# Transformer block with top-2 routed low-rank layers and QK-normed causal attention

A Trainium2 kernel in raw Bass, and a series of changes to it. Each change is traced through the code, then its result is given.

The kernel takes 4096 tokens in eight chunks of four 128-row tiles: layer norm and a routed low-rank layer with residual, a second norm and causal attention with normalized queries and keys, then a third norm and a second routed layer. A build-time list, ORDER, interleaves stages of several chunks, and the queues walk it, each taking its own part of a stage. PE transposes and multiplies into PSUM banks; the vector and scalar queues empty the banks; pool builds constants, squares and masks; sync moves split query and key parts through DRAM. Counting semaphores order the queues, among them const, sums_ok, W_IN[k], parts_out and a Pass object's ready and read counts. A bound on the scores decides whether a general pass, which computes row maxima, runs first.

## The inputs

The reference program's inputs, by name, type and shape:

~~~text
L0_attn_x: float32 [1, 4096, 256]
L0_attn_Wk: float32 [256, 256]
L0_attn_Wq: float32 [256, 256]
L0_attn_Wv: float32 [256, 256]
L0_attn_Wo: float32 [256, 256]
L0_attn_bo: float32 [256]
L0_attn_kln_g: float32 [16]
L0_attn_kln_b: float32 [16]
L0_attn_qln_g: float32 [16]
L0_attn_qln_b: float32 [16]
L0_ffn_base_W: float32 [256, 256]
L0_ffn_base_b: float32 [256]
L0_ffn_shared_A: float32 [16, 256]
L0_ffn_shared_B: float32 [256, 16]
L0_ffn_routed_A: float32 [6, 16, 256]
L0_ffn_routed_B: float32 [6, 256, 16]
L0_ffn_router_W: float32 [6, 256]
L0_ffn_router_b: float32 [6]
~~~

## The kernel

This version passes the check below. Parts that the changes do not touch are left out, as marked.

~~~python
import concourse.bass as bass
from concourse import mybir
from contextlib import ExitStack
import math
F32 = mybir.dt.float32
F16 = mybir.dt.float16
BF16 = mybir.dt.bfloat16
I32 = mybir.dt.int32
ALU = mybir.AluOpType
ACTF = mybir.ActivationFunctionType
AX = mybir.AxisListType
T, D = 4096, 256
P = 128
NT = T // P
NH, HS = 16, 16
NE, R = 6, 16
NR = (NE + 1) * R
NA = NR + NE
EPS = 1e-5
CH = 512
NC = T // CH
TC = CH // P
GH = 4
NG = NH // GH
VL = HS + 1
HR = 64
PARTS = (0, 0, 1), (0, 1, 0)
SH = 3 * HS
SHIFT = 256.0
NEG = -1e30
SAFE = 60.0
SCALE = float(D) ** -0.25
SLOTS = 3
RING = 5
XS = 4
ACC, SIDE = 6, 7
START_BANKS = (7, 5, 4, 3)
NW = 7
BLOCKS = (0, 2, 1, 3)
FETCH = 8 * 16
FLAG_STEPS = 7
MAGIC = float(0x5F3759DF)
# ... lines 43 to 61 left out
UNITS, BATCHES = attention_units()
NU = len(UNITS)
BATCH_OF = {u: b for b, batch in enumerate(BATCHES) for u in batch[2]}
UNIT0 = [min(u for u in range(NU) if UNITS[u][0] == c) for c in range(NC)] + [NU]
GROUP_UNITS = {(c, g): [u for u in range(NU) if UNITS[u][:2] == (c, g)] for c in range(NC) for g in range(NG)}
MASKED = [sum(UNITS[v][3] is not None for v in range(u + 1)) for u in range(NU)]
GROUP_END = {b: NG * batch[0] + batch[1] for b, batch in enumerate(BATCHES) if batch[5]}
LAST_BATCH = {k: b for b, k in GROUP_END.items()}
def front(f, ln, c):
    for k in range(3):
        yield 1.7, f"moments{ln}", (c, k)
    for a in range(2):
        yield 0.8, f"scale{ln}", (c, a)
    for a in range(2):
        yield 1.5, f"turn{ln}", (c, a)
    yield 2, f"inner{f}", c
    for k in range(6):
        yield 1.2, f"route{f}", (c, k)
    yield 1.5, f"weigh{f}", c
    yield 1.5, f"turnin{f}", c
    for a in range(2):
        yield 2.5, f"outer{f}", (c, a)
def prepare(c):
    for k in range(3):
        yield 1.7, "moments1", (c, k)
    for a in range(2):
        yield 0.8, "scale1", (c, a)
    for a in range(2):
        yield 1.5, "turn1", (c, a)
    yield 0, "addbo", c
    if c == 0:
        yield 0, "balance", 0
    tiles = range(TC * c, TC * (c + 1))
    for n in tiles:
        yield 1.8, "qk", n
        if n > tiles[0]:
            yield 0.7, "squares", n - 1
        yield 0.3, "square", n
    yield 1.8, "value", (c, 0)
    yield 0.7, "squares", tiles[-1]
    for k in range(3):
        yield 1.3, "roots", (c, k)
    yield 1.8, "value", (c, 1)
    for n in tiles:
        yield 0.7, "norm", n
    for b in BLOCKS:
        yield 2.5, "heads", (c, b)
def tail(c):
    for stage in ("turnout", "projout"):
        for a in range(2):
            yield 1.5, stage, (c, a)
    yield from front(1, 2, c)
    yield 0, "load", c + XS
def spread(items, first, last):
    items = list(items)
    total = sum(w for w, _, _ in items)
    at, steps = 0.0, {}
    for w, stage, n in items:
        steps.setdefault(first + int(at / total * max(last - first, 1)), []).append((stage, n))
        at += w
    return steps
def startup():
    after = {("scale0", (0, 1)): [("sizes", 0)], ("turn0", (0, 1)): [("weight", 0)], ("route0", (0, 5)): [("weight", 1), ("weight", 2)],
             ("turnin0", 0): [("sizes", 1)], ("outer0", (0, 1)): [("weight", 3), ("weight", 4), ("weight", 5), ("weight", 6)]}
    for _, stage, n in front(0, 0, 0):
        yield stage, n
        yield from after.get((stage, n), [])
def together(*lists):
    steps = [spread(items, 0, 400) for items in lists]
    for k in range(401):
        for s in steps:
            yield from s.get(k, [])
def schedule():
    yield from startup()
    for stage, n in together(prepare(0), front(0, 0, 1)):
        yield stage, n
        if stage == "heads" and n[1] in (2, 3):
            for g in range(2):
                yield "fetch", (0, 2 * (n[1] - 2) + g)
    yield "scores", 0
    yield "scores", 1
    side = {}
    for c in range(NC):
        lists = []
        if c + 1 < NC:
            lists.append(spread(prepare(c + 1), UNIT0[c], max(UNIT0[c + 1] - 12, UNIT0[c] + 6)))
        if c + 2 < NC:
            lists.append(spread(front(0, 0, c + 2), UNIT0[c], UNIT0[c + 1] - 2))
        if c >= 1:
            lists.append(spread(tail(c - 1), UNIT0[c] + 4, UNIT0[c + 1] - 1))
# ... lines 152 to 155 left out
    def scores(u):
        yield "scores", u
        c, g = UNITS[u][:2]
        if u == GROUP_UNITS[c, g][-1]:
            scored.add((c, g))
    def fetch_ready():
        while fetches and (fetches[0][0] - 1, fetches[0][1]) in scored and (fetches[0][0], fetches[0][1] // 2) in split:
            yield "fetch", fetches.pop(0)
# ... lines 164 to 195 left out
ORDER = list(schedule())
def general_order(c):
    if c == 0:
        yield from startup()
    else:
        for _, stage, n in front(0, 0, c):
            yield stage, n
    for _, stage, n in prepare(c):
        yield stage, n
BANK_STAGES = ("sizes", "turn0", "turn1", "turn2", "inner0", "inner1", "turnin0", "turnin1", "outer0", "outer1", "qk", "value", "heads",
               "divide", "turnout", "projout")
SPLIT_STAGES = ("turn0", "turn1", "turn2", "turnin0", "turnin1", "turnout")
def on_scalar(stage, n):
    if stage == "turn0":
        return n[0] <= 3
    if stage == "turnin0":
        return n <= 3
    if stage in ("turn1", "value"):
        return n[0] <= 2
    return stage == "qk" and n // TC <= 2
class Step:
    def __init__(self, sem):
        self.sem, self.n = sem, 0
    def up(self):
        self.n += 1
        return self.sem, 1
    def at(self):
        return self.sem, self.n
class Pass:
    def __init__(self, name, semaphore, order, banks, scalar, x, x_in):
        def s(q):
            return semaphore(f"{name}_{q}")
# ... lines 228 to 253 left out
def heads(t_):
    return t_.rearrange("p (h c) -> p h c", c=HS)
def build(nc, ap, out, always_general=False):
    ctx = ExitStack()
    with ctx:
        def sb(name, shape, dt=F32):
            return ctx.enter_context(nc.sbuf_tensor(name, shape, dt))
        def semaphore(name):
            return ctx.enter_context(nc.semaphore(name))
        parts_d = nc.dram_tensor("parts_d", [2, 2, NH * HS, T], F16, kind="Internal").ap()
        shift_d = nc.dram_tensor("shift_d", [2, NH, T], F16, kind="Internal").ap()
        gains_d = nc.dram_tensor("gains_d", [4, P], F32, kind="Internal").ap()
# ... lines 266 to 330 left out
        ip = [sb(f"ip{f}", [P, TC, NE], I32) for f in range(2)]
        wt = [sb(f"wt{f}", [P, TC, NE + 1]) for f in range(2)]
        gt, eq = ([sb(f"{q}{f}", [P, TC, NE, NE], BF16) for f in range(2)] for q in ("gt", "eq"))
        r3 = [sb(f"r3{f}", [P, 4, TC]) for f in range(2)]
        ss = sb("ss", [P, TC, 2 * NH])
        inv = sb("inv", [P, TC, 2 * NH])
        tmp = sb("tmp", [P, TC, 2 * NH])
        den = sb("den", [P, TC, GH])
        ps = ctx.enter_context(nc.psum_tensor("ps", [P, 8 * CH], F32))
        def bank(b, n=1):
            return ps[:, b * CH:(b + n) * CH]
        x_in = [semaphore(f"x_in{c}") for c in range(NC)]
        out_done = [semaphore(f"out_done{c}") for c in range(NC)]
        W_IN = [semaphore(f"w_in{k}") for k in range(NW)]
        W_NEED = [48, 16, 16 * (NE + 3), 16, 16, 16, 16]
        gains_in, rows_in, vec_in, gains_out = (semaphore(q) for q in ("gains_in", "rows_in", "vec_in", "gains_out"))
        sums_zero, sums_ok = semaphore("sums_zero"), semaphore("sums_ok")
        ones_in, shift_in = semaphore("ones_in"), semaphore("shift_in")
        const, zeroed, bnd, bnd_root = (semaphore(q) for q in ("const", "zeroed", "bnd", "bnd_root"))
        gen_in, gen_mm, gen_max, gen_tr, gen_copy, gen_out = (semaphore(q) for q in (
            "gen_in", "gen_mm", "gen_max", "gen_tr", "gen_copy", "gen_out"))
        s_ok, exp_ok, mask_ok, pv, acc_read, bo_ok = (semaphore(q) for q in ("s_ok", "exp_ok", "mask_ok", "pv", "acc_read", "bo_ok"))
        def x_main(c):
            return x_all[:, c % XS, :, :]
        main = Pass("m", semaphore, ORDER, START_BANKS, on_scalar, x_main, lambda c: (x_in[c], 16))
        gen = Pass("g", semaphore, [q for c in range(NC) for q in general_order(c)], (SIDE,), lambda *_: False, lambda c: xg,
                   lambda c: (gen_in, 16 * (c + 1)))
        out_v = out[0].rearrange("(n p) d -> p n d", p=P)
        x_v = ap["x"][0].rearrange("(n p) d -> p n d", p=P)
        NCONST = 20
        gen_parts = {}
        GEN = {n: [(h, k, j0) for h in range(NH) for k, j0 in enumerate(range(0, (n + 1) * P, 4 * CH))] for n in range(NT)}
        GEN_AT = [sum(len(GEN[m]) for m in range(n)) for n in range(NT + 1)]
        block = ctx.enter_context(nc.Block())
        def weigh(e, K, f, c):
            e.wait_ge(K.wt_ok[f], c + 1)
            e.wait_ge(*K.done[f"inner{f}", c])
            e.tensor_copy(h4[f][:, :, NR:NR + 1], power[0][:, 6:7].unsqueeze(1).broadcast_to([P, TC, 1])).then_inc(K.hw_ok[f], 1)
            e.tensor_tensor(h4[f][:, :, 0:NR].rearrange("p n (e r) -> p n e r", r=R), h4[f][:, :, 0:NR].rearrange("p n (e r) -> p n e r", r=R),
                            wt[f][:, :, :].unsqueeze(3).broadcast_to([P, TC, NE + 1, R]), ALU.mult).then_inc(K.hw_ok[f], 1)
        def square(e, K, n):
            if n >= 1:
                e.wait_ge(K.ss_ok, n)
            if n >= TC and n % TC == 0:
                e.wait_ge(K.high_ok, n)
                e.wait_ge(K.low_ok, n)
            e.wait_ge(*K.done["qk", n])
            e.tensor_tensor(sq[:, :], qn[:, n % TC, :], qn[:, n % TC, :], ALU.mult).then_inc(K.sq_ok, 1)
        def low(e, K, c, b):
            k = TC * c + BLOCKS.index(b)
            e.wait_ge(K.high_ok, k + 1)
            e.tensor_tensor(split[:, 1, b, :], qT[k % 2][:, :], split[:, 0, b, :], ALU.subtract).then_inc(K.low_ok, 1)
        def weight_blocks(k):
            if k == 0:
                return [(raw_a[0:NA, ib * P:(ib + 1) * P], NA, P, ib * NA) for ib in range(2)]
            if k == 2:
                return [(raw_b[:, ob, :], P, NR + 1, ob * P) for ob in range(2)]
            return [(wraw[:, k, ob, ib * P:(ib + 1) * P], P, P, ib * D + ob * P) for ib in range(2) for ob in range(2)]
        def weight_target(k, part):
            b = bank(k % 3)
            if k == 0:
                return aT[:, part, :, :], b[:, 0:2 * NA].rearrange("p (a c) -> p a c", a=2)
            if k == 2:
                return bT[0:NR + 1, part, :], b[0:NR + 1, 0:D]
            dst = {1: baseT[:, part, :, :], 3: qkT[:, part, :, 0:D], 4: qkT[:, part, :, D:2 * D], 5: vT[:, part, :, :], 6: woT[:, part, :, :]}[k]
            return dst, b.rearrange("p (a c) -> p a c", a=2)
        def moved(stage, n, b, part=0):
            if stage in ("turn0", "turn1", "turn2", "turnout"):
                c, a = n
                i = {"turn0": 0, "turn1": 1, "turn2": 2, "turnout": 2}[stage]
                return xnT[i][:, part, :, a * D:(a + 1) * D], bank(b).rearrange("p (b t) -> p b t", b=2)
            if stage in ("turnin0", "turnin1"):
                return hT[int(stage[-1])][:, part, :], bank(b)[0:NR + 1, :]
            if stage == "qk":
                return qn[:, n % TC, :], bank(b)
            c, a = n
            n0 = c * TC + 2 * a
            return vf[:, n0:n0 + 2, :, 0:HS], bank(b).rearrange("p (n h c) -> p n h c", n=2, c=HS)
        @block.sync
        def _(sp):
            def load_x(c):
                sp.dma_start(x_main(c), x_v[:, c * TC:(c + 1) * TC, :]).then_inc(x_in[c], 16)
            def write_parts(K, c, b):
                k, t = TC * c + BLOCKS.index(b), slice(c * CH, (c + 1) * CH)
                sp.wait_ge(K.low_ok, k + 1)
                sp.dma_start(parts_d[:, b // 2, b % 2 * P:(b % 2 + 1) * P, t].rearrange("s p t -> p s t"), split[:, :, b, :]).then_inc(K.parts_out[b], 16)
                if b >= 2:
                    sp.wait_ge(K.parts_out[b], 16 * (c + 1))
                    rows = parts_d[:, 1, b % 2 * P:(b % 2 + 1) * P, t].rearrange("s (p e d) t -> s e d p t", p=4, e=2)
                    for e in range(2):
                        for i, s in enumerate(PARTS[1]):
                            sp.dma_start(keys[HR * e + HS * i:HR * e + HS * (i + 1), b % 2 * 4:b % 2 * 4 + 4, t], rows[s, e]).then_inc(K.k_in[c][b % 2], 16)
            def fetch(K, c, g):
                t = slice(c * CH, (c + 1) * CH)
                if K is main and c >= 1:
                    sp.wait_ge(s_ok, GROUP_UNITS[c - 1, g][-1] + 1)
                sp.wait_ge(K.parts_out[g // 2], 16 * (c + 1))
                rows = parts_d[:, 0, g * GH * HS:(g + 1) * GH * HS, t].rearrange("s (p e d) t -> s e d p t", p=2, e=2)
                shifts = shift_d[:, g * GH:(g + 1) * GH, t].rearrange("s (p e) t -> e s p t", e=2)
                for e in range(2):
                    for i, s in enumerate(PARTS[0]):
                        sp.dma_start(queries[HR * e + HS * i:HR * e + HS * (i + 1), 2 * g:2 * g + 2, :], rows[s, e]).then_inc(K.q_in[g], 16)
                    sp.dma_start(queries[HR * e + SH:HR * e + SH + 2, 2 * g:2 * g + 2, :], shifts[e]).then_inc(K.q_in[g], 16)
            half = lambda w: w.rearrange("(b p) e -> p b e", p=P)
            load_x(0)
# ... lines 436 to 443 left out
            for i, name in enumerate(["qln_g", "qln_b", "kln_g", "kln_b"]):
                sp.dma_start(gains_d[i].rearrange("(h n) -> h n", n=HS), ap[name].partition_broadcast(P // HS)).then_inc(gains_out, 16)
            sp.dma_start(bo[:, :], ap["bo"].partition_broadcast(P)).then_inc(vec_in, 16)
            sp.wait_ge(const, NCONST)
            for e in range(2):
                sp.dma_start(keys[HR * e + SH:HR * e + SH + 2, :, :].rearrange("r p (k t) -> r (p k) t", t=CH),
                             ones.unsqueeze(1).broadcast_to([2, NH // 2 * NC, CH])).then_inc(ones_in, 16)
            for i in range(2):
                sp.dma_start(shift_d.rearrange("r h t -> (r h) t")[:, i * T // 2:(i + 1) * T // 2], zeros).then_inc(shift_in, 16)
            sp.wait_ge(gains_out, 64)
            for i in range(4):
                sp.dma_start(gains[:, i:i + 1], gains_d[i].rearrange("(a n) -> a n", n=1)).then_inc(gains_in, 16)
            load_x(2)
            load_x(3)
            sp.wait_ge(bnd, FLAG_STEPS)
            value = sp.value_load(flag[0:1, 0:1], min_val=0, max_val=1)
            with sp.If(value == 0):
                sp.wait_ge(shift_in, 32)
                sp.wait_ge(ones_in, 32)
                for c in range(NC):
                    if c >= 1:
                        sp.wait_ge(gen_max, GEN_AT[TC * c])
                    else:
                        for k in range(NW):
                            sp.wait_ge(W_IN[k], W_NEED[k])
                    sp.dma_start(xg, x_v[:, c * TC:(c + 1) * TC, :]).then_inc(gen_in, 16)
                    for b in BLOCKS:
# ... lines 471 to 495 left out
        def _(pool):
            def select(o, k, pattern, cm, op, fill):
                pool.memset(o, 0.0).then_inc(const, 1)
                pool.wait_ge(const, 2 * k + 1)
                pool.affine_select(out=o, in_=o, compare_op=op, fill=fill, base=0, pattern=pattern,
                                   channel_multiplier=cm).then_inc(const, 1)
            select(ident[:, :], 0, [[-1, P]], 1, ALU.not_equal, 1.0)
            select(identh[:, :], 1, [[-1, P]], 1, ALU.not_equal, 1.0)
            select(identb[:, :], 2, [[-1, P]], 1, ALU.not_equal, 1.0)
            select(maskN[:, :], 3, [[-1, P]], 1, ALU.is_ge, NEG)
            select(tri[:, :, :], 4, [[-1, NE], [1, NE]], 0, ALU.is_ge, 1.0)
            pool.memset(ones_sq, 1.0).then_inc(const, 1)
            pool.memset(centring, -1.0 / HS).then_inc(const, 1)
            per_head = centring.rearrange("p (h c) -> p h c", c=HS)
            pool.wait_ge(const, 12)
            pool.affine_select(out=per_head, in_=per_head, compare_op=ALU.is_ge, fill=0.0, base=0, pattern=[[-HS, P // HS], [0, HS]],
                               channel_multiplier=1).then_inc(const, 1)
            pool.wait_ge(const, 13)
            pool.affine_select(out=per_head, in_=per_head, compare_op=ALU.is_ge, fill=0.0, base=HS - 1, pattern=[[HS, P // HS], [0, HS]],
                               channel_multiplier=-1).then_inc(const, 1)
            pool.wait_ge(const, 14)
            pool.affine_select(out=centring, in_=centring, compare_op=ALU.not_equal, fill=1.0 - 1.0 / HS, base=0, pattern=[[-1, P]],
                               channel_multiplier=1).then_inc(const, 1)
            for f in range(2):
                pool.memset(wt[f][:, :, 0:1], 1.0).then_inc(const, 1)
            pool.memset(oT[0:2, 0:CH // 2].bitcast(F16), SHIFT).then_inc(const, 1)
            pool.memset(att[:, :, :], 0.0).then_inc(const, 1)
            pool.memset(vf[:, :, :, HS:HS + 1], 1.0).then_inc(const, 1)
            for stage, n in ORDER:
                if stage == "weigh0":
                    weigh(pool, main, 0, n)
                elif stage == "weigh1":
                    weigh(pool, main, 1, n)
                elif stage == "square":
                    square(pool, main, n)
                elif stage == "addbo":
                    pool.wait_ge(vec_in, 32)
                    pool.wait_ge(main.xn_ok[1], 2 * (n + 1))
                    pool.tensor_tensor(x_main(n), x_main(n), bo[:, :].unsqueeze(1).broadcast_to([P, TC, D]), ALU.add).then_inc(bo_ok, 1)
                elif stage == "heads":
                    low(pool, main, *n)
                elif stage == "mask":
                    tiles = probs[:, n % RING, :].rearrange("p (k t) -> p k t", t=P)
                    pool.wait_ge(exp_ok, n + 1)
                    for part in UNITS[n][3]:
                        m = pool.affine_select(out=tiles[:, part, :], in_=tiles[:, part, :], compare_op=ALU.is_ge, fill=0.0, base=0,
                                               pattern=[[0, len(range(8)[part])], [1, P]], channel_multiplier=-1)
                    m.then_inc(mask_ok, 1)
        @block.scalar
        def _(act):
            half = lambda w: w.rearrange("(b p) r -> p b r", p=P)
            for i, name in enumerate(["qln_g", "qln_b", "kln_g", "kln_b"]):
                act.dma_start(gain_rows[:, i, :], ap[name].rearrange("(a n) -> a n", a=1)).then_inc(rows_in, 16)
            act.dma_start(raw_b[:, :, 0:R], half(ap["shared_B"])).then_inc(W_IN[2], 16)
            for e_ in range(NE):
                act.dma_start(raw_b[:, :, R + e_ * R:R + (e_ + 1) * R], half(ap["routed_B"][e_])).then_inc(W_IN[2], 16)
            for b in range(2):
                act.dma_start(raw_b[:, b, NR:NR + 1], ap["base_b"][b * P:(b + 1) * P].rearrange("(a n) -> a n", n=1)).then_inc(W_IN[2], 16)
            act.wait_ge(bnd, 3)
            act.activation(bound[:, 8:12], bound[:, 4:8], ACTF.Sqrt, bias=0.0, scale=1.0).then_inc(bnd_root, 1)
            act.wait_ge(sums_zero, 1)
            for k in range(NW):
                raw = raw_a[0:NA, :] if k == 0 else raw_b if k == 2 else wraw[:, k, :, :]
                rows = NA if k == 0 else P
                col = k if k < 3 else k + 1
                scrap = sq[0:rows, 0:D] if k == 0 else sq[:, 0:2 * (NR + 1)].rearrange("p (a c) -> p a c", a=2) if k == 2 else sq[:, :].rearrange("p (a c) -> p a c", a=2)
                if k >= 1:
                    act.wait_ge(sums_ok, k)
                act.wait_ge(W_IN[k], W_NEED[k])
                act.activation(scrap, raw, ACTF.Square, bias=0.0, scale=1.0, accum_out=sums[0:rows, col:col + 1]).then_inc(sums_ok, 1)
            for stage, n in ORDER:
                if stage == "weight":
                    dst, src = weight_target(n, 0)
                    act.wait_ge(main.w_turned, n + 1)
                    act.activation(dst, src, ACTF.Copy).then_inc(main.w_high, 1)
                elif stage in BANK_STAGES and on_scalar(stage, n):
                    act.wait_ge(main.ready, main.use[stage, n])
                    dst, src = moved(stage, n, main.bank[stage, n])
                    m = act.activation(dst, src, ACTF.Copy)
                    m.then_inc(main.high_act if stage in SPLIT_STAGES else main.read_act, 1)
                elif stage == "exp":
                    u = n
                    if u >= RING:
                        act.wait_ge(pv, BATCH_OF[u - RING] + 1)
                    act.wait_ge(s_ok, u + 1)
                    act.activation(probs[:, u % RING, :], bank(2 * (u % SLOTS), 2), ACTF.Exp, bias=0.0, scale=1.0).then_inc(exp_ok, 1)
        @block.vector
        def _(dve):
            def rsqrt_seed(own, y, v, z):
                dve.wait_ge(*own.at())
                dve.tensor_scalar(z.bitcast(I32), v.bitcast(I32), 1, None, ALU.logical_shift_right).then_inc(*own.up())
                dve.wait_ge(*own.at())
                dve.tensor_scalar(y.bitcast(I32), z.bitcast(I32), -1.0, MAGIC, ALU.mult, ALU.add).then_inc(*own.up())
            def rsqrt_steps(own, y, v, z, count):
                for _ in range(count):
                    dve.wait_ge(*own.at())
                    dve.scalar_tensor_tensor(out=z, in0=y, scalar=-0.5, in1=y, op0=ALU.mult, op1=ALU.mult).then_inc(*own.up())
                    dve.wait_ge(*own.at())
                    dve.tensor_tensor(z, z, v, ALU.mult).then_inc(*own.up())
                    dve.wait_ge(*own.at())
                    dve.scalar_tensor_tensor(out=y, in0=z, scalar=1.5, in1=y, op0=ALU.add, op1=ALU.mult).then_inc(*own.up())
            def moments(K, ln, c, k):
                own, x = K.own, K.x(c)
                if k == 0:
                    if ln == 0:
                        dve.wait_ge(*K.x_in(c))
                    elif ln == 1:
                        dve.wait_ge(*K.done["outer0", (c, 1)])
                    else:
                        dve.wait_ge(*K.done["projout", (c, 1)])
# ... lines 606 to 614 left out
                else:
                    rsqrt_steps(own, rstd[ln][:, :], var[ln][:, 0, :], var[ln][:, 1, :], 3)
            def scale(K, ln, c, a):
                x = K.x(c)
                dve.wait_ge(*K.own.at())
                for i in (2 * a, 2 * a + 1):
                    m = dve.tensor_scalar(xn[ln][:, i, :], x[:, i, :], mv[ln][:, i, 0:1], rstd[ln][:, i:i + 1], ALU.subtract, ALU.mult)
                m.then_inc(K.xn_ok[ln], 1)
            def move(K, stage, n):
                dst, src = moved(stage, n, K.bank[stage, n])
                if stage == "value":
                    dve.wait_ge(const, NCONST)
                dve.wait_ge(K.ready, K.use[stage, n])
                dve.tensor_copy(dst, src).then_inc(K.read, 1)
            def move_parts(K, stage, n):
# ... lines 630 to 637 left out
                dve.tensor_tensor(low, src, high, ALU.subtract).then_inc(K.read, 1)
            def sizes(K, s):
                own, key = K.own, ("sizes", s)
                dve.wait_ge(K.ready, K.use[key])
# ... lines 642 to 674 left out
                dve.tensor_scalar(power[s][:, :].bitcast(I32), wxi[:, :], 23, None, ALU.logical_shift_left).then_inc(*own.up())
                dve.wait_ge(const, NCONST)
                dve.wait_ge(*own.at())
                for i in range(3 if s == 0 else 4):
# ... lines 679 to 682 left out
            def weight_low(K, k):
                high, src = weight_target(k, 0)
                dve.wait_ge(K.w_high, k + 1)
                dve.tensor_tensor(weight_target(k, 1)[0], src, high, ALU.subtract).then_inc(K.w_ok, 1)
            def inner(K, f, c):
                key = (f"inner{f}", c)
                tiles = bank(K.bank[key])[:, 0:TC * NA].rearrange("p (n c) -> p n c", n=TC)
                dve.wait_ge(vec_in, 32)
                dve.wait_ge(K.ready, K.use[key])
                dve.scalar_tensor_tensor(out=lg[f][:, :, :], in0=tiles[:, :, NR:NA], scalar=power[0][:, 4:5],
                                         in1=rb[:, :].unsqueeze(1).broadcast_to([P, TC, NE]), op0=ALU.mult, op1=ALU.add).then_inc(*K.own.up())
                dve.tensor_scalar(h4[f][:, :, 0:NR], tiles[:, :, 0:NR], power[0][:, 3:4], None, ALU.mult).then_inc(K.read, 1)
            def route(K, f, c, k):
# ... lines 696 to 712 left out
                elif k == 1:
# ... lines 714 to 716 left out
                    dve.tensor_scalar(fp_.bitcast(I32), ip_, 23, None, ALU.logical_shift_left).then_inc(*own.up())
                    dve.tensor_scalar(e_, fr_, coef[9], None, ALU.mult).then_inc(*own.up())
                    for i in range(8, 6, -1):
                        dve.wait_ge(*own.at())
                        dve.scalar_tensor_tensor(out=e_, in0=e_, scalar=coef[i], in1=fr_, op0=ALU.add, op1=ALU.mult).then_inc(*own.up())
                elif k == 2:
                    for i in range(6, 0, -1):
                        dve.wait_ge(*own.at())
                        dve.scalar_tensor_tensor(out=e_, in0=e_, scalar=coef[i], in1=fr_, op0=ALU.add, op1=ALU.mult).then_inc(*own.up())
                elif k == 3:
                    dve.scalar_tensor_tensor(out=e_, in0=e_, scalar=1.0, in1=fp_, op0=ALU.add, op1=ALU.mult).then_inc(*own.up())
                    dve.wait_ge(*own.at())
                    dve.tensor_reduce(r[:, 1, :].unsqueeze(2), e_, AX.X, ALU.add).then_inc(*own.up())
                    dve.tensor_tensor(gt_, other, each, ALU.is_gt).then_inc(*own.up())
                    dve.tensor_tensor(eq_, other, each, ALU.is_equal).then_inc(*own.up())
                elif k == 4:
                    dve.wait_ge(const, NCONST)
                    dve.tensor_tensor(eq_, eq_, tri[:, :, :].unsqueeze(1).broadcast_to([P, TC, NE, NE]), ALU.mult).then_inc(*own.up())
                    dve.wait_ge(*own.at())
                    dve.tensor_tensor(gt_, gt_, eq_, ALU.add).then_inc(*own.up())
                    dve.wait_ge(*own.at())
                    dve.tensor_reduce(rank_.unsqueeze(3), gt_, AX.X, ALU.add).then_inc(*own.up())
                    dve.wait_ge(*own.at())
                    dve.scalar_tensor_tensor(out=rank_, in0=rank_, scalar=2.0, in1=e_, op0=ALU.is_lt, op1=ALU.mult).then_inc(*own.up())
                else:
                    dve.tensor_reduce(r[:, 2, :].unsqueeze(2), rank_, AX.X, ALU.add).then_inc(*own.up())
# ... lines 743 to 748 left out
                    dve.wait_ge(*own.at())
                    dve.tensor_tensor(wt[f][:, :, 1:NE + 1], rank_, per_tile(3), ALU.mult).then_inc(K.wt_ok[f], 1)
            def outer(K, f, c, a):
                key, x = (f"outer{f}", (c, a)), K.x(c)[:, 2 * a:2 * a + 2, :]
                dve.wait_ge(K.ready, K.use[key])
                dve.scalar_tensor_tensor(out=x, in0=bank(K.bank[key]).rearrange("p (n d) -> p n d", n=2), scalar=power[0][:, 5:6], in1=x,
                                         op0=ALU.mult, op1=ALU.add).then_inc(K.read, 1)
            def sum_squares(K, n):
                dve.wait_ge(K.sq_ok, n + 1)
                dve.tensor_reduce(ss[:, n % TC, :].unsqueeze(2), heads(sq[:, :]), AX.X, ALU.add).then_inc(K.ss_ok, 1)
            def roots(K, c, k):
                v, y, z = (t_[:, :, :].rearrange("p n h -> p (n h)") for t_ in (ss, inv, tmp))
                if k == 0:
                    dve.wait_ge(K.ss_ok, TC * (c + 1))
                    for i in range(2):
                        part = ss[:, :, i * NH:(i + 1) * NH]
                        dve.tensor_scalar(part, part, 1.0 / HS, epsq[:, i:i + 1], ALU.mult, ALU.add).then_inc(*K.own.up())
                    rsqrt_seed(K.own, y, v, z)
                else:
                    rsqrt_steps(K.own, y, v, z, k)
            def norm(K, n):
                q = heads(qn[:, n % TC, :])
                dve.wait_ge(K.sq_ok, n + 1)
                dve.wait_ge(*K.own.at())
                dve.tensor_tensor(q, q, inv[:, n % TC, :].unsqueeze(2).broadcast_to([P, 2 * NH, HS]), ALU.mult).then_inc(K.norm_ok, 1)
            def turn_heads(K, c, b):
                k = TC * c + BLOCKS.index(b)
                q = qT[k % 2][:, :]
                if k >= 2:
                    dve.wait_ge(K.low_ok, k - 1)
                dve.wait_ge(K.ss_ok, TC * (c + 1))
                dve.wait_ge(*K.balanced)
                dve.wait_ge(K.ready, K.use["heads", (c, b)])
                g = 2 * (b // 2)
                dve.tensor_scalar(q, bank(K.bank["heads", (c, b)]), scaled[:, g:g + 1], scaled[:, g + 1:g + 2], ALU.mult, ALU.add).then_inc(K.read, 1)
                if c >= 1:
                    dve.wait_ge(K.parts_out[b], 16 * c)
                dve.wait_ge(*K.done["heads", (c, b)])
                dve.tensor_copy(split[:, 0, b, :], q).then_inc(K.high_ok, 1)
            def front_and_heads(K, stage, n):
# ... lines 789 to 805 left out
                elif stage in ("route0", "route1"):
                    route(K, int(stage[-1]), *n)
                elif stage in ("outer0", "outer1"):
                    outer(K, int(stage[-1]), *n)
                elif stage == "squares":
                    sum_squares(K, n)
                elif stage == "roots":
                    roots(K, *n)
                elif stage == "norm":
                    norm(K, n)
                elif stage == "heads":
                    turn_heads(K, *n)
            def balance(K):
                own = K.own
                dve.wait_ge(gains_in, 64)
                dve.scalar_tensor_tensor(out=absg[:, :], in0=gains[:, :], scalar=-1.0, in1=gains[:, :], op0=ALU.mult, op1=ALU.max).then_inc(*own.up())
                dve.wait_ge(*own.at())
                dve.scalar_tensor_tensor(out=size[:, :], in0=absg[:, 0::2], scalar=float(HS) ** 0.5, in1=absg[:, 1::2],
                                         op0=ALU.mult, op1=ALU.add).then_inc(*own.up())
                dve.wait_ge(*own.at())
                dve.tensor_scalar(size[:, :], size[:, :], 1e-18, 1e18, ALU.max, ALU.min).then_inc(*own.up())
                dve.wait_ge(*own.at())
                dve.tensor_scalar(expo[:, :], size[:, :].bitcast(I32), 23, None, ALU.logical_shift_right).then_inc(*own.up())
                dve.wait_ge(*own.at())
                dve.tensor_copy(size[:, :], expo[:, :]).then_inc(*own.up())
                dve.wait_ge(*own.at())
                dve.tensor_tensor(size[:, 0:1], size[:, 1:2], size[:, 0:1], ALU.subtract).then_inc(*own.up())
                dve.wait_ge(*own.at())
                dve.tensor_scalar(expo[:, 0:1], size[:, 0:1], 0.5, 127.0, ALU.mult, ALU.add).then_inc(*own.up())
                dve.wait_ge(*own.at())
                dve.tensor_scalar(expo[:, 1:2], expo[:, 0:1], -1.0, 254.0, ALU.mult, ALU.add).then_inc(*own.up())
                dve.wait_ge(*own.at())
                dve.tensor_scalar(size[:, :].bitcast(I32), expo[:, :], 23, None, ALU.logical_shift_left).then_inc(*own.up())
                dve.wait_ge(*own.at())
                for i in range(4):
                    dve.scalar_tensor_tensor(out=scaled[:, i:i + 1], in0=gains[:, i:i + 1], scalar=SCALE, in1=size[:, i // 2:i // 2 + 1],
                                             op0=ALU.mult, op1=ALU.mult).then_inc(*own.up())
                K.balanced = own.at()
            own = Step(bnd)
            dve.memset(sums[:, :], 0.0).then_inc(sums_zero, 1)
            dve.wait_ge(rows_in, 64)
            dve.tensor_reduce(bound[:, 0:4].unsqueeze(2), gain_rows[:, :, :], AX.X, ALU.max, apply_absolute_value=True).then_inc(*own.up())
            dve.wait_ge(*own.at())
            dve.tensor_tensor(gain_rows[:, :, :], gain_rows[:, :, :], gain_rows[:, :, :], ALU.mult).then_inc(*own.up())
            dve.wait_ge(*own.at())
            dve.tensor_reduce(bound[:, 4:8].unsqueeze(2), gain_rows[:, :, :], AX.X, ALU.add).then_inc(*own.up())
            bv = bound[:, :].rearrange("p (k b c) -> p k b c", k=4, c=2)
            dve.wait_ge(bnd_root, 1)
            dve.scalar_tensor_tensor(out=bound[:, 12:14], in0=bv[:, 0, :, 0], scalar=float(HS) ** 0.5, in1=bv[:, 2, :, 1],
                                     op0=ALU.mult, op1=ALU.add).then_inc(*own.up())
            dve.wait_ge(*own.at())
            dve.tensor_tensor(bound[:, 14:15], bound[:, 12:13], bound[:, 13:14], ALU.mult).then_inc(*own.up())
            dve.wait_ge(*own.at())
            dve.tensor_scalar(bound[:, 15:16], bound[:, 14:15], SCALE * SCALE, -1.0 if always_general else SAFE, ALU.mult, ALU.is_le).then_inc(*own.up())
            dve.wait_ge(*own.at())
            dve.tensor_copy(flag[:, :], bound[:, 15:16]).then_inc(*own.up())
            dve.memset(bank(ACC), 0.0).then_inc(zeroed, 1)
            dve.wait_ge(*own.at())
            value = dve.value_load(flag[0:1, 0:1], min_val=0, max_val=1)
            with dve.If(value == 0):
                for c in range(NC):
# ... lines 867 to 878 left out
                    for n in range(TC * c, TC * (c + 1)):
                        dve.wait_ge(*gen.own.at())
                        for i, (h, k, j0) in enumerate(GEN[n]):
                            dve.wait_ge(gen_mm, GEN_AT[n] + i + 1)
                            dve.tensor_reduce(mx2[:, h, k:k + 1], bank(0, 4)[:, 0:min(4 * CH, (n + 1) * P - j0)], AX.X, ALU.max).then_inc(gen_max, 1)
                        dve.wait_ge(gen_max, GEN_AT[n + 1])
                        if len(GEN[n]) == NH:
# ... lines 886 to 904 left out
            for stage, n in ORDER:
# ... lines 906 to 912 left out
                elif stage == "divide":
                    g = n % NG
                    tiles = bank(main.bank["divide", n]).rearrange("p (n q c) -> p n q c", n=TC, q=GH)
                    dve.wait_ge(main.ready, main.use["divide", n])
                    dve.reciprocal(den[:, :, :], tiles[:, :, :, HS]).then_inc(*main.own.up())
                    dve.wait_ge(*main.own.at())
                    dve.tensor_tensor(att[:, :, g * GH * HS:(g + 1) * GH * HS].rearrange("p n (q c) -> p n q c", q=GH), tiles[:, :, :, 0:HS],
                                      den[:, :, :].unsqueeze(3).broadcast_to([P, TC, GH, HS]), ALU.mult).then_inc(main.read, 1)
                elif stage == "projout":
                    c, a = n
# ... lines 923 to 928 left out
        def _(pe):
            def mm(o, lhsT, rhs, start, stop):
                return pe.matmul(o, lhsT, rhs, start=start, stop=stop, skip_group_check=True)
            def side_bank(K, key):
                if K.last[key]:
                    pe.wait_ge(*K.last[key])
                return bank(K.bank[key])
            def mm_parts(o, lhsT, rhs, start, stop):
                mm(o, lhsT(0), rhs(0), start, False)
                mm(o, lhsT(0), rhs(1), False, False)
                return mm(o, lhsT(1), rhs(0), False, stop)
            def sizes(K, s):
                key = ("sizes", s)
                b = side_bank(K, key)
                pe.wait_ge(const, NCONST)
                pe.wait_ge(sums_ok, 3 if s == 0 else NW)
                mm(b[:, 0:4], ones_sq, sums[:, 4 * s:4 * s + 4], True, True).then_inc(K.ready, 1)
            def weight(K, k):
                if k >= 3:
                    pe.wait_ge(K.w_ok, k - 2)
                pe.wait_ge(K.sid_ok, k + 1)
                pe.wait_ge(W_IN[k], W_NEED[k])
                blocks = weight_blocks(k)
                for i, (src, rows, cols, at) in enumerate(blocks):
                    m = mm(bank(k % 3)[0:cols, at:at + rows], src, turners[0:rows, k, 0:rows], i == 0, i == len(blocks) - 1)
                m.then_inc(K.w_turned, 1)
            def turn(K, ln, c, a):
                key = (f"turn{ln}", (c, a))
                b = side_bank(K, key)
                pe.wait_ge(const, NCONST)
                pe.wait_ge(K.xn_ok[ln], 2 * c + a + 1)
                for ib in range(2):
                    for i in range(2):
                        m = pe.transpose(b[:, ib * D + i * P:ib * D + (i + 1) * P], xn[ln][:, 2 * a + i, ib * P:(ib + 1) * P], ident[:, :])
                m.then_inc(K.ready, 1)
# ... lines 964 to 974 left out
            def turn_inner(K, f, c):
                key = (f"turnin{f}", c)
                b = side_bank(K, key)
                pe.wait_ge(K.hw_ok[f], 2 * (c + 1))
                for i in range(TC):
                    m = pe.transpose(b[0:NR + 1, i * P:(i + 1) * P], h4[f][:, i, :], ident[:, :])
                m.then_inc(K.ready, 1)
# ... lines 982 to 1012 left out
            def turn_heads(K, c, b):
                o = side_bank(K, ("heads", (c, b)))
                pe.wait_ge(K.norm_ok, TC * (c + 1))
                for i in range(TC):
                    m = pe.transpose(o[:, i * P:(i + 1) * P], qn[:, i, b * P:(b + 1) * P], ident[:, :])
                m.then_inc(K.ready, 1)
            def front_and_heads(K, stage, n):
# ... lines 1020 to 1037 left out
                elif stage == "heads":
                    turn_heads(K, *n)
            pe.wait_ge(bnd, FLAG_STEPS)
            flag_value = pe.value_load(flag[0:1, 0:1], min_val=0, max_val=1)
            with pe.If(flag_value == 0):
                for c in range(NC):
                    for stage, n in general_order(c):
                        front_and_heads(gen, stage, n)
                    for n in range(TC * c, TC * (c + 1)):
                        pe.wait_ge(gen.w_ok, NW)
                        pe.wait_ge(ones_in, 32)
                        for i in range(2):
                            pe.wait_ge(gen.k_in[c][i], 6 * 16)
                        for g in range(NG):
                            pe.wait_ge(gen.q_in[g], FETCH * (c + 1))
# ... lines 1053 to 1071 left out
            def scores(u):
# ... lines 1073 to 1080 left out
                if u == GROUP_UNITS[c, g][0]:
                    pe.wait_ge(main.q_in[g], FETCH * (c + 1))
                    if g % 2 == 0:
                        pe.wait_ge(main.k_in[c][g // 2], 6 * 16)
                for h, j, q0, w, b, col in blocks:
                    half = slice(HR * (h % 2), HR * (h % 2) + SH + 2)
# ... lines 1087 to 1145 left out
INPUTS = {
# ... lines 1147 to 1151 left out
def kernel(**inputs):
# ... lines 1153 to 1157 left out
    for name, short in INPUTS.items():
        a = np.ascontiguousarray(inputs[name])
        arrays[f"in_{short}"] = a
        aps[short] = nc.dram_tensor(f"in_{short}", a.shape, mybir.dt.from_np(a.dtype), kind="ExternalInput").ap()
    shape = tuple(inputs["L0_attn_x"].shape)
    out = nc.dram_tensor("out_x", shape, F32, kind="ExternalOutput").ap()
# ... lines 1164 to 1167 left out
~~~

## The check

Each version is built for the chip and then run in the instruction-level simulator with its race detector on. The run must end, and the outputs must be finite and agree with the reference within bounds. A version can fail by a data race (a PSUM bank conflict among them), a semaphore race, a deadlock, NaN or inf, wrong values, a read of memory that it has not written, or a refusal by the build. The simulator fills memory that was never written with NaN and refuses most reads of bytes that still belong to an earlier tile.

## Change 1, to the kernel above

~~~diff
--- before.py
+++ after.py
@@ -90,6 +90,8 @@
         yield 1.5, "turn1", (c, a)
     yield 0, "addbo", c
     if c == 0:
+        yield 0, "weight", 5
+        yield 0, "weight", 6
         yield 0, "balance", 0
     tiles = range(TC * c, TC * (c + 1))
     for n in tiles:
@@ -122,18 +124,18 @@
     return steps
 def startup():
     after = {("scale0", (0, 1)): [("sizes", 0)], ("turn0", (0, 1)): [("weight", 0)], ("route0", (0, 5)): [("weight", 1), ("weight", 2)],
-             ("turnin0", 0): [("sizes", 1)], ("outer0", (0, 1)): [("weight", 3), ("weight", 4), ("weight", 5), ("weight", 6)]}
+             ("weigh0", 0): [("sizes", 1)], ("turnin0", 0): [("weight", 3), ("weight", 4)]}
     for _, stage, n in front(0, 0, 0):
         yield stage, n
         yield from after.get((stage, n), [])
 def together(*lists):
-    steps = [spread(items, 0, 400) for items in lists]
+    steps = [spread(items, first, last) for items, first, last in lists]
     for k in range(401):
         for s in steps:
             yield from s.get(k, [])
 def schedule():
     yield from startup()
-    for stage, n in together(prepare(0), front(0, 0, 1)):
+    for stage, n in together((prepare(0), 0, 280), (front(0, 0, 1), 30, 400)):
         yield stage, n
         if stage == "heads" and n[1] in (2, 3):
             for g in range(2):
@@ -344,7 +346,7 @@
         W_IN = [semaphore(f"w_in{k}") for k in range(NW)]
         W_NEED = [48, 16, 16 * (NE + 3), 16, 16, 16, 16]
         gains_in, rows_in, vec_in, gains_out = (semaphore(q) for q in ("gains_in", "rows_in", "vec_in", "gains_out"))
-        sums_zero, sums_ok = semaphore("sums_zero"), semaphore("sums_ok")
+        sums_zero, sums_ok, warm = semaphore("sums_zero"), semaphore("sums_ok"), semaphore("warm")
         ones_in, shift_in = semaphore("ones_in"), semaphore("shift_in")
         const, zeroed, bnd, bnd_root = (semaphore(q) for q in ("const", "zeroed", "bnd", "bnd_root"))
         gen_in, gen_mm, gen_max, gen_tr, gen_copy, gen_out = (semaphore(q) for q in (
@@ -406,6 +408,13 @@
             c, a = n
             n0 = c * TC + 2 * a
             return vf[:, n0:n0 + 2, :, 0:HS], bank(b).rearrange("p (n h c) -> p n h c", n=2, c=HS)
+        def read_keys(e_, K, c, b):
+            t = slice(c * CH, (c + 1) * CH)
+            e_.wait_ge(K.parts_out[b], 16 * (c + 1))
+            rows = parts_d[:, 1, b % 2 * P:(b % 2 + 1) * P, t].rearrange("s (p e d) t -> s e d p t", p=4, e=2)
+            for e in range(2):
+                for i, s in enumerate(PARTS[1]):
+                    e_.dma_start(keys[HR * e + HS * i:HR * e + HS * (i + 1), b % 2 * 4:b % 2 * 4 + 4, t], rows[s, e]).then_inc(K.k_in[c][b % 2], 16)
         @block.sync
         def _(sp):
             def load_x(c):
@@ -414,12 +423,8 @@
                 k, t = TC * c + BLOCKS.index(b), slice(c * CH, (c + 1) * CH)
                 sp.wait_ge(K.low_ok, k + 1)
                 sp.dma_start(parts_d[:, b // 2, b % 2 * P:(b % 2 + 1) * P, t].rearrange("s p t -> p s t"), split[:, :, b, :]).then_inc(K.parts_out[b], 16)
-                if b >= 2:
-                    sp.wait_ge(K.parts_out[b], 16 * (c + 1))
-                    rows = parts_d[:, 1, b % 2 * P:(b % 2 + 1) * P, t].rearrange("s (p e d) t -> s e d p t", p=4, e=2)
-                    for e in range(2):
-                        for i, s in enumerate(PARTS[1]):
-                            sp.dma_start(keys[HR * e + HS * i:HR * e + HS * (i + 1), b % 2 * 4:b % 2 * 4 + 4, t], rows[s, e]).then_inc(K.k_in[c][b % 2], 16)
+                if b >= 2 and not (K is main and c == 0):
+                    read_keys(sp, K, c, b)
             def fetch(K, c, g):
                 t = slice(c * CH, (c + 1) * CH)
                 if K is main and c >= 1:
@@ -546,13 +551,15 @@
             half = lambda w: w.rearrange("(b p) r -> p b r", p=P)
             for i, name in enumerate(["qln_g", "qln_b", "kln_g", "kln_b"]):
                 act.dma_start(gain_rows[:, i, :], ap[name].rearrange("(a n) -> a n", a=1)).then_inc(rows_in, 16)
+            act.wait_ge(sums_zero, 1)
+            act.activation(bound[:, 12:13], sums[0:1, 0:1], ACTF.Sqrt, bias=0.0, scale=1.0).then_inc(warm, 1)
             act.dma_start(raw_b[:, :, 0:R], half(ap["shared_B"])).then_inc(W_IN[2], 16)
+            act.wait_ge(bnd, 3)
+            act.activation(bound[:, 8:12], bound[:, 4:8], ACTF.Sqrt, bias=0.0, scale=1.0).then_inc(bnd_root, 1)
             for e_ in range(NE):
                 act.dma_start(raw_b[:, :, R + e_ * R:R + (e_ + 1) * R], half(ap["routed_B"][e_])).then_inc(W_IN[2], 16)
             for b in range(2):
                 act.dma_start(raw_b[:, b, NR:NR + 1], ap["base_b"][b * P:(b + 1) * P].rearrange("(a n) -> a n", n=1)).then_inc(W_IN[2], 16)
-            act.wait_ge(bnd, 3)
-            act.activation(bound[:, 8:12], bound[:, 4:8], ACTF.Sqrt, bias=0.0, scale=1.0).then_inc(bnd_root, 1)
             act.wait_ge(sums_zero, 1)
             for k in range(NW):
                 raw = raw_a[0:NA, :] if k == 0 else raw_b if k == 2 else wraw[:, k, :, :]
@@ -573,6 +580,8 @@
                     dst, src = moved(stage, n, main.bank[stage, n])
                     m = act.activation(dst, src, ACTF.Copy)
                     m.then_inc(main.high_act if stage in SPLIT_STAGES else main.read_act, 1)
+                elif stage == "fetch" and n[0] == 0 and n[1] % 2 == 0:
+                    read_keys(act, main, 0, 2 + n[1] // 2)
                 elif stage == "exp":
                     u = n
                     if u >= RING:
@@ -851,6 +860,7 @@
             dve.tensor_reduce(bound[:, 4:8].unsqueeze(2), gain_rows[:, :, :], AX.X, ALU.add).then_inc(*own.up())
             bv = bound[:, :].rearrange("p (k b c) -> p k b c", k=4, c=2)
             dve.wait_ge(bnd_root, 1)
+            dve.wait_ge(warm, 1)
             dve.scalar_tensor_tensor(out=bound[:, 12:14], in0=bv[:, 0, :, 0], scalar=float(HS) ** 0.5, in1=bv[:, 2, :, 1],
                                      op0=ALU.mult, op1=ALU.add).then_inc(*own.up())
             dve.wait_ge(*own.at())
~~~

This change moves the weight and sizes stages, gives the two start-up lists separate windows, adds a warm-up Sqrt on the scalar queue, and issues chunk 0's key reads there. Two things are to be checked: whether the warm-up's read of sums[0:1, 0:1] is complete before the first Square's accum_out writes that column, and whether act's parts_out waits in read_keys depend only on earlier ORDER entries.

The warm-up reads `sums[0:1, 0:1]` and raises only `warm`. Later on the same queue the Square for k = 0 has col 0 and `accum_out=sums[0:rows, col:col + 1]`, with rows = NA = 118, so it writes the element the warm-up reads. Between the two, act waits for `bnd` at 3, `sums_zero` at 1 and `W_IN[0]` at 48. dve raises `bnd` to 3 before `dve.wait_ge(warm, 1)`, the only wait on `warm`, and `sums_zero` is raised ahead of the warm-up. No semaphore orders the read before the write.

On a chip the read would be over: the Trainium skill's page "ScalarE: Activation LUTs" gives back-to-back ACTIVATEs about 93 ns of overlap, and the bound Sqrt lies between. The check wants a semaphore regardless.

Entry fetch (0, 0) follows heads (0, 2), and fetch (0, 2) follows heads (0, 3). `parts_out[2]` and `parts_out[3]` are fed by `write_parts` after `low_ok` 2 and 4, raised in those heads entries, so that place holds. The write to `sums` remains unordered with the warm-up's read.

Verdict: it fails with a data race.

Result: the version failed with a data race.

~~~text
RaceCondition: Single-core race (core 0)
WRITE(sums) without proper synchronization with prior op READ(sums) which is Activation instruction #5, but this WRITE is only synchronized with Activation instructions through #0.
Prior Instruction I-1900 : ACT Activation wait:S[sums_zero]>=1 out=[dt.float32@bound_set+12:[[16, 1], [1, 1]]] in=[dt.float32@sums_set:[[8, 1], [1, 1]], 0, 1, 0] func=ActivationFunctionType.Sqrt  update:S[warm]++1
Current Instruction I-1914 : ACT Activation wait:S[w_in0]>=48 out=[dt.float32@sq_set:[[512, 118], [1, 256]], dt.float32@sums_set:[[8, 118], [1, 1]]] in=[dt.float32@ring_set:[[5120, 118], [1, 256]], 0, 1, 0] func=ActivationFunctionType.Square  update:S[sums_ok]++1
~~~

## Change 2, to the kernel above

This one passes the check and is taken as given; a later change starts from it.

~~~diff
--- before.py
+++ after.py
@@ -344,7 +344,7 @@
         W_IN = [semaphore(f"w_in{k}") for k in range(NW)]
         W_NEED = [48, 16, 16 * (NE + 3), 16, 16, 16, 16]
         gains_in, rows_in, vec_in, gains_out = (semaphore(q) for q in ("gains_in", "rows_in", "vec_in", "gains_out"))
-        sums_zero, sums_ok = semaphore("sums_zero"), semaphore("sums_ok")
+        sums_zero, sums_ok, warm = semaphore("sums_zero"), semaphore("sums_ok"), semaphore("warm")
         ones_in, shift_in = semaphore("ones_in"), semaphore("shift_in")
         const, zeroed, bnd, bnd_root = (semaphore(q) for q in ("const", "zeroed", "bnd", "bnd_root"))
         gen_in, gen_mm, gen_max, gen_tr, gen_copy, gen_out = (semaphore(q) for q in (
@@ -406,6 +406,13 @@
             c, a = n
             n0 = c * TC + 2 * a
             return vf[:, n0:n0 + 2, :, 0:HS], bank(b).rearrange("p (n h c) -> p n h c", n=2, c=HS)
+        def read_keys(e_, K, c, b):
+            t = slice(c * CH, (c + 1) * CH)
+            e_.wait_ge(K.parts_out[b], 16 * (c + 1))
+            rows = parts_d[:, 1, b % 2 * P:(b % 2 + 1) * P, t].rearrange("s (p e d) t -> s e d p t", p=4, e=2)
+            for e in range(2):
+                for i, s in enumerate(PARTS[1]):
+                    e_.dma_start(keys[HR * e + HS * i:HR * e + HS * (i + 1), b % 2 * 4:b % 2 * 4 + 4, t], rows[s, e]).then_inc(K.k_in[c][b % 2], 16)
         @block.sync
         def _(sp):
             def load_x(c):
~~~

## Change 3, to the kernel above

~~~diff
--- before.py
+++ after.py
@@ -559,8 +559,6 @@
                 rows = NA if k == 0 else P
                 col = k if k < 3 else k + 1
                 scrap = sq[0:rows, 0:D] if k == 0 else sq[:, 0:2 * (NR + 1)].rearrange("p (a c) -> p a c", a=2) if k == 2 else sq[:, :].rearrange("p (a c) -> p a c", a=2)
-                if k >= 1:
-                    act.wait_ge(sums_ok, k)
                 act.wait_ge(W_IN[k], W_NEED[k])
                 act.activation(scrap, raw, ACTF.Square, bias=0.0, scale=1.0, accum_out=sums[0:rows, col:col + 1]).then_inc(sums_ok, 1)
             for stage, n in ORDER:
@@ -817,7 +815,7 @@
                     turn_heads(K, *n)
             def balance(K):
                 own = K.own
-                dve.wait_ge(gains_in, 64)
+                dve.wait_ge(gains_in, 16)
                 dve.scalar_tensor_tensor(out=absg[:, :], in0=gains[:, :], scalar=-1.0, in1=gains[:, :], op0=ALU.mult, op1=ALU.max).then_inc(*own.up())
                 dve.wait_ge(*own.at())
                 dve.scalar_tensor_tensor(out=size[:, :], in0=absg[:, 0::2], scalar=float(HS) ** 0.5, in1=absg[:, 1::2],
~~~

This change removes act's wait on sums_ok between successive Square activations and lowers balance's wait on gains_in from 64 to 16. Two things are to be checked: whether successive Squares' writes to the shared scrap in sq are ordered without that wait, and whether gains_in at 16 implies that all four columns of gains have landed before absg is computed.

The Square for k = 0 writes its scrap to `sq[0:rows, 0:D]`, 118 partitions by 256 columns. The one for k = 1 writes all of `sq[:, :]`, so both write that 118 by 256 region. Before k = 1, act now waits only for `W_IN[1]` at 16, a weight load's count. The first Square signals its completion on `sums_ok`, and act's loop no longer waits for it. Issue order on the queue is not completion, so the second write to `sq` is unordered against the first. A chip's results would not suffer from that, since `square` rewrites `sq` before `sum_squares` reads it, but the check demands an order.

Four DMAs fill the columns of `gains`, each adding 16 to `gains_in`, 64 in all. A wait for 16 does not cover the four columns that `absg` reads, which is a second fault. It is met later: `balance` follows startup, where dve's `sizes` 0 needs pe's matmul, and that needs `sums_ok` at 3. The first two Squares have collided in `sq` by then.

Verdict: it fails with a data race.

Result: the version failed with a data race.

~~~text
RaceCondition: Single-core race (core 0)
WRITE(sq) without proper synchronization with prior op WRITE(sq) which is Activation instruction #15, but this WRITE is only synchronized with Activation instructions through #0.
Prior Instruction I-1926 : ACT Activation wait:S[w_in0]>=48 out=[dt.float32@sq_set:[[512, 118], [1, 256]], dt.float32@sums_set:[[8, 118], [1, 1]]] in=[dt.float32@ring_set:[[5120, 118], [1, 256]], 0, 1, 0] func=ActivationFunctionType.Square  update:S[sums_ok]++1
Current Instruction I-1928 : ACT Activation wait:S[w_in1]>=16 out=[dt.float32@sq_set:[[512, 128], [1, 512]], dt.float32@sums_set+1:[[8, 128], [1, 1]]] in=[dt.float32@ring_set+512:[[5120, 128], [1, 512]], 0, 1, 0] func=ActivationFunctionType.Square  update:S[sums_ok]++1
~~~

## Change 4, on top of change 2

~~~diff
--- before.py
+++ after.py
@@ -90,6 +90,8 @@
         yield 1.5, "turn1", (c, a)
     yield 0, "addbo", c
     if c == 0:
+        yield 0, "weight", 5
+        yield 0, "weight", 6
         yield 0, "balance", 0
     tiles = range(TC * c, TC * (c + 1))
     for n in tiles:
@@ -122,7 +124,7 @@
     return steps
 def startup():
     after = {("scale0", (0, 1)): [("sizes", 0)], ("turn0", (0, 1)): [("weight", 0)], ("route0", (0, 5)): [("weight", 1), ("weight", 2)],
-             ("turnin0", 0): [("sizes", 1)], ("outer0", (0, 1)): [("weight", 3), ("weight", 4), ("weight", 5), ("weight", 6)]}
+             ("weigh0", 0): [("sizes", 1)], ("turnin0", 0): [("weight", 3), ("weight", 4)]}
     for _, stage, n in front(0, 0, 0):
         yield stage, n
         yield from after.get((stage, n), [])
@@ -421,12 +423,8 @@
                 k, t = TC * c + BLOCKS.index(b), slice(c * CH, (c + 1) * CH)
                 sp.wait_ge(K.low_ok, k + 1)
                 sp.dma_start(parts_d[:, b // 2, b % 2 * P:(b % 2 + 1) * P, t].rearrange("s p t -> p s t"), split[:, :, b, :]).then_inc(K.parts_out[b], 16)
-                if b >= 2:
-                    sp.wait_ge(K.parts_out[b], 16 * (c + 1))
-                    rows = parts_d[:, 1, b % 2 * P:(b % 2 + 1) * P, t].rearrange("s (p e d) t -> s e d p t", p=4, e=2)
-                    for e in range(2):
-                        for i, s in enumerate(PARTS[1]):
-                            sp.dma_start(keys[HR * e + HS * i:HR * e + HS * (i + 1), b % 2 * 4:b % 2 * 4 + 4, t], rows[s, e]).then_inc(K.k_in[c][b % 2], 16)
+                if b >= 2 and not (K is main and c == 0):
+                    read_keys(sp, K, c, b)
             def fetch(K, c, g):
                 t = slice(c * CH, (c + 1) * CH)
                 if K is main and c >= 1:
@@ -553,14 +551,16 @@
             half = lambda w: w.rearrange("(b p) r -> p b r", p=P)
             for i, name in enumerate(["qln_g", "qln_b", "kln_g", "kln_b"]):
                 act.dma_start(gain_rows[:, i, :], ap[name].rearrange("(a n) -> a n", a=1)).then_inc(rows_in, 16)
+            act.wait_ge(sums_zero, 1)
+            act.activation(bound[:, 12:13], sums[0:1, 0:1], ACTF.Sqrt, bias=0.0, scale=1.0).then_inc(warm, 1)
             act.dma_start(raw_b[:, :, 0:R], half(ap["shared_B"])).then_inc(W_IN[2], 16)
+            act.wait_ge(bnd, 3)
+            act.activation(bound[:, 8:12], bound[:, 4:8], ACTF.Sqrt, bias=0.0, scale=1.0).then_inc(bnd_root, 1)
             for e_ in range(NE):
                 act.dma_start(raw_b[:, :, R + e_ * R:R + (e_ + 1) * R], half(ap["routed_B"][e_])).then_inc(W_IN[2], 16)
             for b in range(2):
                 act.dma_start(raw_b[:, b, NR:NR + 1], ap["base_b"][b * P:(b + 1) * P].rearrange("(a n) -> a n", n=1)).then_inc(W_IN[2], 16)
-            act.wait_ge(bnd, 3)
-            act.activation(bound[:, 8:12], bound[:, 4:8], ACTF.Sqrt, bias=0.0, scale=1.0).then_inc(bnd_root, 1)
-            act.wait_ge(sums_zero, 1)
+            act.wait_ge(warm, 1)
             for k in range(NW):
                 raw = raw_a[0:NA, :] if k == 0 else raw_b if k == 2 else wraw[:, k, :, :]
                 rows = NA if k == 0 else P
@@ -580,6 +580,8 @@
                     dst, src = moved(stage, n, main.bank[stage, n])
                     m = act.activation(dst, src, ACTF.Copy)
                     m.then_inc(main.high_act if stage in SPLIT_STAGES else main.read_act, 1)
+                elif stage == "fetch" and n[0] == 0 and n[1] % 2 == 0:
+                    read_keys(act, main, 0, 2 + n[1] // 2)
                 elif stage == "exp":
                     u = n
                     if u >= RING:
@@ -858,6 +860,7 @@
             dve.tensor_reduce(bound[:, 4:8].unsqueeze(2), gain_rows[:, :, :], AX.X, ALU.add).then_inc(*own.up())
             bv = bound[:, :].rearrange("p (k b c) -> p k b c", k=4, c=2)
             dve.wait_ge(bnd_root, 1)
+            dve.wait_ge(warm, 1)
             dve.scalar_tensor_tensor(out=bound[:, 12:14], in0=bv[:, 0, :, 0], scalar=float(HS) ** 0.5, in1=bv[:, 2, :, 1],
                                      op0=ALU.mult, op1=ALU.add).then_inc(*own.up())
             dve.wait_ge(*own.at())
~~~

This change moves the weight and sizes stages, adds a warm-up Sqrt that signals warm, moves the bound Sqrt earlier, and issues chunk 0's key reads from the scalar queue. Two things are to be checked: whether the wait on warm orders the warm-up's accesses to sums and bound against later writers, and whether act's parts_out waits in read_keys depend only on earlier ORDER entries.

dve's memset of `sums` raises `sums_zero`, and act waits for it before the warm-up reads `sums[0:1, 0:1]`. The warm-up raises `warm` on completion, and `act.wait_ge(warm, 1)` stands before the Square loop, whose k = 0 pass writes that column. The warm-up's output `bound[:, 12:13]` is next written by dve's operation on `bound[:, 12:14]`, behind `dve.wait_ge(warm, 1)`. The bound Sqrt touches only columns 4 to 11. Its wait for `bnd` at 3 needs `rows_in` at 64, whose four DMAs precede it on act. The accesses are ordered and no circle forms.

`schedule` yields fetch (0, 0) directly after heads (0, 2), and fetch (0, 2) after heads (0, 3). `read_keys` waits there for `parts_out[2]` and `parts_out[3]` at 16, which `write_parts` supplies after `low_ok` 2 and 4. Pool raises those behind `high_ok` 2 and 4 from dve, all in those heads entries. `write_parts` skips the key reads of main's chunk 0, so each `k_in[0]` semaphore gets 2 * 3 DMAs once, its 6 * 16. Weights still run 0 to 6, each once, and `sizes` 1 still precedes weight 3.

Verdict: it passes the check.

Result: the version passed the check.
